# A change to a kernel

A Trainium2 kernel in raw Bass. Each change is traced through the code before it is run; then its result is given, and at the end why.

## The inputs

From the reference program:

~~~python
kernel_name = 'mk_hybrid_d4_jaxref_r8_c36e2b'
~~~

The reference program's inputs, by name, type and shape:

~~~text
L0_attn_a_hidden_states: float32 [2, 1024, 128]
L0_attn_a_Wq: float32 [128, 128]
L0_attn_a_Wk: float32 [128, 128]
L0_attn_a_Wv: float32 [128, 128]
L0_attn_a_Wb: float32 [4, 128]
L0_attn_a_conv_q_w: float32 [128, 4]
L0_attn_a_conv_k_w: float32 [128, 4]
L0_attn_a_conv_v_w: float32 [128, 4]
L0_attn_a_fir_short_filt: float32 [4, 32, 5]
L0_attn_a_fir_long_filt: float32 [4, 32, 64]
L0_attn_a_gate_W1: float32 [128, 144]
L0_attn_a_gate_b1: float32 [128]
L0_attn_a_gate_W2: float32 [4, 128]
L0_attn_a_gate_b2: float32 [4]
L0_attn_a_gate_copy_bias: float32 [4]
L0_attn_a_gate_log_temp: float32 [4]
L0_attn_a_o_norm_w: float32 [32]
L0_attn_a_Wo: float32 [128, 128]
L0_attn_b_W_in: float32 [512, 128]
L0_attn_b_conv_w: float32 [256, 4]
L0_attn_b_conv_b: float32 [256]
L0_attn_b_W_x: float32 [40, 256]
L0_attn_b_W_dt: float32 [256, 8]
L0_attn_b_b_dt: float32 [256]
L0_attn_b_A_log: float32 [256, 16]
L0_attn_b_D: float32 [256]
L0_attn_b_W_out: float32 [128, 256]
L0_ffn_ln_g: float32 [128]
L0_ffn_ln_b: float32 [128]
L0_ffn_abel_w: float32 [128, 128]
L0_ffn_abel_b: float32 [128]
L0_ffn_gate_w_moe: float32 [128, 8]
L0_ffn_gate_b_moe: float32 [8]
L0_ffn_w1: float32 [8, 128, 512]
L0_ffn_b1: float32 [8, 512]
L0_ffn_w2: float32 [8, 512, 128]
L0_ffn_b2: float32 [8, 128]
L0_ffn_gens: float32 [3, 128, 128]
L0_ffn_mix_w: float32 [256, 1]
L0_ffn_mix_b: float32 [1]
L1_attn_a_Wq: float32 [128, 128]
L1_attn_a_Wk: float32 [128, 128]
L1_attn_a_Wv: float32 [128, 128]
L1_attn_a_Wo: float32 [128, 128]
L1_attn_b_w_qk: float32 [128, 128]
L1_attn_b_w_v: float32 [128, 128]
L1_attn_b_w_out: float32 [128, 128]
L1_attn_b_b_out: float32 [128]
L1_attn_b_rotations: float32 [16, 8, 4]
L1_ffn_w1_w: float32 [512, 128]
L1_ffn_w1_s: float32 [512]
L1_ffn_w2_w: float32 [512, 128]
L1_ffn_w2_s: float32 [512]
L1_ffn_h1_w: float32 [512, 512]
L1_ffn_h1_s: float32 [512]
L1_ffn_h2_w: float32 [512, 512]
L1_ffn_h2_s: float32 [512]
L1_ffn_w3_w: float32 [128, 512]
L1_ffn_w3_s: float32 [128]
L2_attn_a_mu0: float32 [128]
L2_attn_a_W_x0: float32 [160, 128]
L2_attn_a_W_x2: float32 [128, 160]
L2_attn_a_x_bias: float32 [5, 128]
L2_attn_a_W_r: float32 [64, 128]
L2_attn_a_W_w1: float32 [64, 128]
L2_attn_a_W_w2: float32 [64, 64]
L2_attn_a_b_w2: float32 [64]
L2_attn_a_W_k: float32 [64, 128]
L2_attn_a_W_v: float32 [128, 128]
L2_attn_a_W_g: float32 [128, 128]
L2_attn_a_bonus: float32 [4, 16]
L2_attn_a_gn_weight: float32 [128]
L2_attn_a_gn_bias: float32 [128]
L2_attn_a_W_o: float32 [128, 128]
L2_attn_b_WQ: float32 [128, 128]
L2_attn_b_WK: float32 [128, 128]
L2_attn_b_WV: float32 [128, 128]
L2_ffn_router_w: float32 [128, 16]
L2_ffn_wg_r: float32 [16, 128, 32]
L2_ffn_wu_r: float32 [16, 128, 32]
L2_ffn_wd_r: float32 [16, 32, 128]
L2_ffn_wg_s: float32 [2, 128, 64]
L2_ffn_wu_s: float32 [2, 128, 64]
L2_ffn_wd_s: float32 [2, 64, 128]
L3_attn_a_queries_weight: float32 [128, 128]
L3_attn_b_Wq: float32 [128, 128]
L3_attn_b_bq: float32 [128]
L3_attn_b_Wk: float32 [128, 128]
L3_attn_b_bk: float32 [128]
L3_attn_b_Wv: float32 [128, 128]
L3_attn_b_bv: float32 [128]
L3_attn_b_Wo: float32 [128, 128]
L3_attn_b_bo: float32 [128]
L3_ffn_Wg: float32 [128, 8]
L3_ffn_W1: float32 [8, 128, 512]
L3_ffn_b1: float32 [8, 512]
L3_ffn_W2: float32 [8, 512, 128]
L3_ffn_b2: float32 [8, 128]
~~~

## The kernel

This version passes the check below. Parts that the changes do not touch are left out, as marked.

~~~python
from contextlib import ExitStack, contextmanager
import numpy as np
import concourse.bass as bass
from concourse import mybir
F32 = mybir.dt.float32
BF16 = mybir.dt.bfloat16
U32 = mybir.dt.uint32
ALU = mybir.AluOpType
ACT = mybir.ActivationFunctionType
AX = mybir.AxisListType
P = 128
D = 128
BATCH = 2
SEQ = 1024
# ... lines 15 to 56 left out
        return scope.enter_context(self.nc.sbuf_tensor(f"{name}_{self.buffers}", shape, dt))
LOG_AND_EXP = 6
def load_log_and_exp(nc):
# ... lines 60 to 66 stand in the diff
        if beside is not None:
            @block.gpsimd
            def _(pool):
                beside(pool, Link(pool, pool_own))
        @block.tensor
        def _(pe):
            def center(b):
                nc.tensor.matmul(PS[:, b, :], k.center_mat[:, :], src[:, blk(b)], start=True, stop=True).then_inc(centered, 1)
# ... lines 75 to 79 left out
            variance(0)
            center(2)
            variance(1)
# ... lines 83 to 88 stand in the diff
                act.wait_ge(centered, b + 1)
                nc.scalar.activation(sq[:, blk(b)], PS[:, b, :], ACT.Square).then_inc(squared, 1)
            def root(b):
                act.wait_ge(var_ready, b + 1)
                nc.scalar.activation(rstd[:, blk(b)], PS[:, 4 + b, :], ACT.Ln, bias=k.eps_col[:, 0:1]).then_inc(log_done, 1)
                act.wait_ge(log_done, b + 1)
# ... lines 95 to 102 left out
            if gain is not None:
                for b in range(NBLK):
                    act.wait_ge(scaled, b + 1)
                    nc.scalar.activation(dst[:, blk(b)], dst[:, blk(b)], ACT.Identity, scale=gain, bias=shift)
        @block.vector
        def _(dve):
            for b in range(NBLK):
                dve.wait_ge(root_done, b + 1)
                nc.vector.tensor_tensor(dst[:, blk(b)], PS[:, b, :], rstd[:, blk(b)], ALU.mult).then_inc(scaled, 1)
def layernorm_twice(k, src, once, twice, gain, shift, beside=None):
    nc, PS = k.nc, k.PS
    sq, rstd, tiny = k.lnA, k.rstd2, k.tiny_col
    TB = BLK // P
    with stage(nc, "mean_ready", "centered", "squared", "var_ready", "std_ready", "rstd_ready", "spread_ready", "scaled_twice", "scaled_once", "pool_own") as (block, mean_ready, centered, squared, var_ready, std_ready, rstd_ready, spread_ready, scaled_twice, scaled_once, pool_own):
        if beside is not None:
            @block.gpsimd
            def _(pool):
                beside(pool, Link(pool, pool_own))
        @block.tensor
        def _(pe):
# ... lines 123 to 133 left out
            for b in range(NBLK):
                nc.tensor.matmul(PS[:, b, :], k.mean_mat[:, :], src[:, blk(b)], start=True, stop=True).then_inc(mean_ready, 1)
# ... lines 136 to 141 left out
        def _(act):
# ... lines 143 to 149 left out
            def gained(b):
                act.wait_ge(scaled_twice, b + 1)
                nc.scalar.activation(twice[:, blk(b)], twice[:, blk(b)], ACT.Identity, scale=gain, bias=shift)
# ... lines 153 to 161 left out
        def _(dve):
            def center(b):
                dve.wait_ge(mean_ready, b + 1)
                nc.vector.tensor_tensor(once[:, blk(b)], src[:, blk(b)], PS[:, b, :], ALU.subtract).then_inc(centered, 1)
# ... lines 166 to 187 left out
def l3_ffn(k):
    nc, PS, W = k.nc, k.PS, k.W
# ... lines 190 to 192 left out
    with ExitStack() as st:
# ... lines 194 to 199 left out
        R, HALF, LOW = sb("mr_r", [P, 2, NTILE]), sb("mr_half", [P, 2, NTILE]), sb("mr_low", [P, 2, NTILE])
# ... lines 201 to 230 left out
        layernorm(k, k.X, k.XN, beside=tables)
        with stage(nc, "cleared", "logits_ready", "shifted", "exp_done", "picked", "ranked", "counted", "in_tile", "in_place", "named", "numbered", "found", "placed", "turned", "rows_copied",
                   "rows_stored", "x_turned", "x_copied", "hid_ready", "hid_done", "y_ready", "y_taken",
                   "diag_made", "block_0", "block_1", "block_2", "block_3", "mixed", "own_d") as (
                       block, cleared, logits_ready, shifted, exp_done, picked, ranked, counted, in_tile, in_place, named, numbered, found, placed, turned, rows_copied,
# ... lines 236 to 239 left out
            def _(sp):
                for b in range(NBLK):
                    sp.wait_ge(rows_copied, b + 1)
# ... lines 243 to 270 left out
            def _(pe):
# ... lines 272 to 294 left out
                mm.then_inc(logits_ready, 1)
                for b in range(NBLK):
                    for j in range(TB):
# ... lines 298 to 303 stand in the diff
                    for t in range(NTILE - 1):
                        mm = nc.tensor.matmul(rank[:, t + 1:NTILE, :], ALL[:, :], OH[:, q, t:t + 1, :].to_broadcast([P, NTILE - 1 - t, E]), start=False, stop=(t == NTILE - 2))
                    mm.then_inc(ranked, 1)
                    if q == 0:
# ... lines 308 to 313 stand in the diff
                    pe.wait_ge(numbered, q + 1)
                    for t in range(NTILE):
# ... lines 316 to 322 stand in the diff
                    if e + 1 < E:
                        turn(e + 1)
                    hidden(e)
# ... lines 326 to 331 stand in the diff
                        for q in range(2):
                            mm = nc.tensor.matmul(PS[:, b, blk(j, P)], YG[:, q, TB * b + j, :], DG[:, q, TB * b + j, :], start=(q == 0), stop=(q == 1))
                    mm.then_inc(mixed, 1)
            @block.scalar
            def _(act):
                for b in range(NBLK):
                    act.wait_ge(turned, b + 1)
                    nc.scalar.activation(XT[:, TB * b:TB * b + TB, :].rearrange("p a b -> p (a b)"), PS[:, 1 + b, :], ACT.Identity).then_inc(rows_copied, 1)
# ... lines 340 to 437 left out
def expm_product(k):
    nc, PS, g = k.nc, k.PS, k.W["L0_ffn_gens"]
    ORDER, SQ = 12, 4
# ... lines 441 to 443 left out
    with ExitStack() as st:
# ... lines 445 to 452 left out
        with stage(nc, "g2_ready", "g2_copied", "g4_ready", "g4_copied", "g3_ready", "summed", "horner", "square_ready", "square_copied", "last_ready", "last_copied", "turn_ready", "turn_copied", "own_d") as (block, g2_ready, g2_copied, g4_ready, g4_copied, g3_ready, summed, horner, square_ready, square_copied, last_ready, last_copied, turn_ready, turn_copied, own_d):
            @block.tensor
            def _(pe):
# ... lines 456 to 479 left out
                last = T[(SQ - 1) % 2]
                for m in range(3):
                    s = 1 if m == 0 else 0
                    mm = nc.tensor.matmul(PS[:, 0, blk(m, P)], last[:, 1 - s, m, :], last[:, s, m, :], start=True, stop=True)
# ... lines 484 to 534 left out
def l0_ffn(k):
    nc, PS, W = k.nc, k.PS, k.W
# ... lines 537 to 545 left out
    with ExitStack() as st:
# ... lines 547 to 594 left out
        layernorm_twice(k, k.X, XL, k.XN, W["L0_ffn_ln_g"], W["L0_ffn_ln_b"], beside=tables)
        with stage(nc, "logits_ready", "parted", "gated", "picked", "ranked", "counted", "in_tile", "in_place", "named", "numbered", "found", "placed", "stepped", "turned", "rows_copied",
                   "rows_stored", "abel_ready", "abel_done", "w1_copied", "x_turned", "x_copied", "hid_ready", "hid_done", "y_ready", "y_taken",
                   "diag_made", "block_0", "block_1", "block_2", "block_3", "moe_ready", "moe_copied", "rot_ready", "differed", "mix_ready", "own_d") as (
                       block, logits_ready, parted, gated, picked, ranked, counted, in_tile, in_place, named, numbered, found, placed, stepped, turned, rows_copied,
# ... lines 600 to 603 left out
            def _(sp):
                for b in range(NBLK):
                    sp.wait_ge(rows_copied, b + 1)
# ... lines 607 to 627 left out
            def _(pe):
                def abel(b):
                    pe.wait_ge(rows_copied, b + 1)
# ... lines 631 to 686 left out
                for q in range(2):
                    rank = PS[:, 5 + q, 0:NTILE * E].rearrange("p (t e) -> p t e", e=E)
                    nc.tensor.matmul(rank, UPTO[:, :], OH[:, q, :, :], start=True, stop=False)
                    for t in range(NTILE - 1):
# ... lines 691 to 697 stand in the diff
                    pe.wait_ge(numbered, q + 1)
                    for t in range(NTILE):
                        pe.wait_ge(in_place, NTILE * q + t + 1)
                        mm = nc.tensor.matmul(whose, INPLACE[:, q, t, :], PAYLOAD[:, q, t, :, :], start=(q == 0 and t == 0), stop=(q == 1 and t == NTILE - 1))
                mm.then_inc(found, 1)
# ... lines 703 to 708 stand in the diff
                turn(2)
                steps[1] = hidden(1)
# ... lines 711 to 714 left out
                    output(n - 2, steps[n - 2])
                output(TILES - 2, steps[TILES - 2])
# ... lines 717 to 722 stand in the diff
                mixture(2)
                rotate(1)
# ... lines 725 to 732 left out
            def _(act):
# ... lines 734 to 736 left out
                for b in range(NBLK):
                    act.wait_ge(turned, b + 1)
                    nc.scalar.activation(XT[:, TB * b:TB * b + TB, :].rearrange("p a b -> p (a b)"), PS[:, 1 + b, :], ACT.Identity).then_inc(rows_copied, 1)
# ... lines 740 to 885 left out
def l1_ffn(k):
    nc, PS, W = k.nc, k.PS, k.W
    C = 4
    layernorm(k, k.X, k.XN)
    with ExitStack() as st:
        S, HA, HB, G = (k.sbuf(st, "l1f_" + n, [P, C, BLK], F32) for n in ("S", "HA", "HB", "G"))
        UP_BANK = (5, 6, 7, 4)
        with stage(nc, "s_ready", "s_done", "up_ready", "a_done", "h1_ready", "h1_done", "h2_ready", "h2_done", "y_ready", "added") as (block, s_ready, s_done, up_ready, a_done, h1_ready, h1_done, h2_ready, h2_done, y_ready, added):
            @block.tensor
            def _(pe):
# ... lines 896 to 925 left out
                for b in range(NBLK):
                    gates(b)
                    if b:
                        third(b - 1)
                    ups(b)
# ... lines 931 to 936 stand in the diff
                    for c in range(C):
                        act.wait_ge(s_ready, C * b + c + 1)
                        if b:
# ... lines 940 to 975 left out
def l2_ffn(k):
    nc, PS, W = k.nc, k.PS, k.W
# ... lines 978 to 980 left out
    with ExitStack() as st:
# ... lines 982 to 992 left out
        def layer_constants(pool, own):
# ... lines 994 to 997 left out
        layernorm(k, k.X, k.XN, beside=layer_constants)
# ... lines 999 to 1147 left out
HG = 4
NT = SEQ // P
def zero_bank(nc, k, bank):
    return nc.tensor.matmul(k.PS[:, bank, :], k.zeros16[:, 0:P], k.zeros16[:, :], start=True, stop=False, skip_group_check=True)
# ... lines 1152 to 1154 left out
def head_attention(k, pre, causal):
    nc, PS, W = k.nc, k.PS, k.W
    HALF = NT // 2
    if causal:
# ... lines 1159 to 1167 left out
    if causal:
        place = {j: n for n, j in enumerate((3, 2, 1, 0))} , {j: n for n, j in enumerate((0, 7, 1, 6, 2, 5, 3, 4))}
        second.sort(key=lambda piece: (piece[0], place[piece[0]][piece[1]]))
    G1, G2, NX, UNITS = len(first), len(second), 12, 4 * BATCH
    N1, N2 = HG * G1, HG * G2
    opens = [min(y for y in range(G2) if second[y][0] == h) for h in range(2)]
    closes = [max(y for y in range(G2) if second[y][0] == h) for h in range(2)]
    cuts = [[i for i in range(NT) if (i == j if causal else abs(i - j) == 1) and c <= i * P < e] for h, j, c, e in second]
    masks_first = lambda x: [j for j in range(first[x][1] // P, first[x][2] // P) if (j == first[x][0] if causal else j != first[x][0])]
# ... lines 1177 to 1179 left out
    SLOPES = 6 if causal else 0
# ... lines 1181 to 1186 left out
    head_first = lambda x, t: 2 * ((t if causal else t + x) % 2) + t // 2
    asked_by = lambda slot: -(-slot * N1 // N2)
    SPLIT_AT, NORM_AT = ((2, 6), (4, 8)) if causal else ((2, 5), (4, 6))
    head_second = lambda t: 2 * (1 - t % 2) + t // 2
    with ExitStack() as st:
# ... lines 1192 to 1201 left out
        if causal:
# ... lines 1203 to 1224 left out
        with ExitStack() as early:
# ... lines 1226 to 1231 left out
            if causal:
# ... lines 1233 to 1235 left out
            def layer_constants(pool, own):
# ... lines 1237 to 1251 left out
                if causal:
# ... lines 1253 to 1255 left out
            def slope_table(pool, own):
# ... lines 1257 to 1265 left out
                for n in range(3):
                    own(pool.tensor_scalar(SLR[:, n, :], SH[:, n, :], RM[:, n:n + 1], None, ALU.mult))
# ... lines 1268 to 1274 stand in the diff
                    m = 2 * b
                    queue.wait_ge(mid_done, m + 1)
# ... lines 1277 to 1282 left out
                def _(pe):
                    for b in range(NBLK):
                        for side in range(2):
                            m = 2 * b + side
                            if m >= 6:
                                pe.wait_ge(rest_done, m - 5)
                            nc.tensor.matmul(PS[:, m % 6, :], W[pre + ("Wk" if side else "Wq")], k.XN[:, blk(b)], start=True, stop=True).then_inc(proj, 1)
                        if b >= 2:
                            pe.wait_ge(v_out, b - 1)
# ... lines 1292 to 1297 stand in the diff
                        act.wait_ge(rest_done, m + 1)
                        nc.scalar.activation(CUT3[:, m % 4, 1, :], REST[:, m % 2, :], ACT.Identity).then_inc(mid_done, 1)
                    def store(m):
# ... lines 1301 to 1306 left out
                    for m in range(2 * NBLK):
# ... lines 1308 to 1310 left out
                        nc.scalar.activation(CUT3[:, m % 4, 0, :], PS[:, m % 6, :], ACT.Identity, bias=0.0 if causal else W[pre + ("bk" if m % 2 else "bq")]).then_inc(high_done, 1)
# ... lines 1312 to 1318 left out
                def _(dve):
# ... lines 1320 to 1322 left out
                    def rest(m):
# ... lines 1324 to 1326 left out
                        if causal:
                            nc.vector.tensor_tensor(REST[:, m % 2, :], PS[:, m % 6, :], CUT3[:, m % 4, 0, :], ALU.subtract).then_inc(rest_done, 1)
                        else:
                            nc.vector.scalar_tensor_tensor(out=REST[:, m % 2, :], in0=PS[:, m % 6, :], scalar=W[pre + ("bk" if m % 2 else "bq")], in1=CUT3[:, m % 4, 0, :], op0=ALU.add, op1=ALU.subtract).then_inc(rest_done, 1)
                    def take_values(b):
                        dve.wait_ge(v_proj, b + 1)
                        src = PS[:, 6 + b % 2, :].rearrange("p (t h d) -> p t h d", t=HALF, h=16)
                        out = V1[:, HALF * b:HALF * b + HALF, :, 1:9]
                        if causal:
                            nc.vector.tensor_copy(out, src).then_inc(v_out, 1)
                        else:
                            bv = W[pre + "bv"].rearrange("p (h d) -> p h d", h=16).unsqueeze(1).to_broadcast([P, HALF, 16, 8])
                            nc.vector.tensor_tensor(out, src, bv, ALU.add).then_inc(v_out, 1)
# ... lines 1340 to 1354 left out
                def _(pool):
# ... lines 1356 to 1359 left out
                    if causal:
# ... lines 1361 to 1368 left out
        with stage(nc, "s_ready", "s_maxed", "padded", "m_turned", "own_d", "m_split", "st_ready", "exp_done", "pv_done",
                   "ot_done", "o_turned", "rec_done", "normed", "gathered", "oc_done", "y_ready", "y_added") as (
                block, s_ready, s_maxed, padded, m_turned, own_d, m_split, st_ready, exp_done, pv_done,
# ... lines 1372 to 1374 left out
            def _(pe):
# ... lines 1376 to 1386 left out
                def score(u, x, t):
                    n = N1 * u + HG * x + t
                    i, c, e = first[x]
                    lane, g = divmod(head_first(x, t), EACH)
                    if x == 0 and t == 0:
                        pe.wait_ge(LOADED[u % 3], 16 * LOADS * (u // 3 + 1))
                        pe.wait_ge(PLACED, 16 * LANES * (3 if causal else 1))
                        if causal:
                            pe.wait_ge(SLOPED[u % 3], 16 * HG * (u // 3 + 1))
                    if n >= 3:
                        pe.wait_ge(s_maxed, n - 2)
# ... lines 1398 to 1401 left out
                def mask(bank, at, kind, lane):
                    rows = lane_rows(lane, 64)
                    for half, eye, above in ((lane, k.identb, ABOVE), (1 - lane, EYE2, OTHER)):
                        a, b = (64 * half, P) if kind == 0 else (0, 64 + 64 * half)
                        mm = nc.tensor.matmul(PS[:, bank, at + a:at + b], eye[rows, :], above[rows, kind, a:b], start=False, stop=True, skip_group_check=True)
                    return mm
                def score_masks(u, x, t):
                    n = N1 * u + HG * x + t
# ... lines 1410 to 1433 left out
                def values(u, x):
# ... lines 1435 to 1440 left out
                    for g in range(HG):
                        mm = nc.tensor.matmul(PS[32 * g:32 * g + 9, 6, c - BLK * h:e - BLK * h], V1[:, NT * (u // 4) + j, HG * (u % 4) + g, :], PT[:, (G2 * u + x) % SLOTS, g, 0:e - c],
                                              start=False, stop=(x == closes[h]), skip_group_check=True)
# ... lines 1444 to 1463 left out
                for p in range(UNITS + 2):
                    for x in range(NX):
# ... lines 1466 to 1488 left out
                                turned_masks(p - 1, x, t)
                        if 1 <= p <= UNITS and 1 <= x <= G2:
# ... lines 1491 to 1496 stand in the diff
                    act.wait_ge(pv_done, G2 * u + closes[h] + 1)
                    if u:
# ... lines 1499 to 1526 left out
            if causal:
# ... lines 1528 to 1556 left out
            def _(dve):
                own = Link(dve, own_d)
                def maxima(u, x):
                    i, c, e = first[x]
                    for t in range(HG):
                        n, g = N1 * u + HG * x + t, head_first(x, t)
                        dve.wait_ge(s_ready, n + 1)
                        sc = PS[:, n % 3, 0:e - c]
                        best = MP[:, u % 2, c // BLK if causal else 0, i, g:g + 1]
                        nc.vector.tensor_reduce(best, sc, AX.X, ALU.max).then_inc(s_maxed, 1)
                def pad(u, h):
                    dve.wait_ge(s_maxed, N1 * u + (N1 if h else HG * HALF))
                    out = NM[:, h, :, :].rearrange("p g i -> p i g")
                    m = MP[:, u % 2, :, HALF * h:HALF * h + HALF, :]
                    if causal and h:
# ... lines 1572 to 1591 left out
                def add(b, h):
                    dve.wait_ge(y_ready, 2 * b + h + 1)
                    xb = k.X[:, SEQ * b + BLK * h:SEQ * b + BLK * h + BLK]
                    if causal:
# ... lines 1596 to 1623 left out
def l2b(k):
    nc, PS, W = k.nc, k.PS, k.W
# ... lines 1626 to 1632 left out
    UNITS, SLOTS = len(units), 3
    with ExitStack() as st:
# ... lines 1635 to 1645 left out
        def layer_constants(pool, own):
# ... lines 1647 to 1650 left out
        layernorm(k, k.X, k.XN, beside=layer_constants)
# ... lines 1652 to 1678 left out
        with stage(nc, "scores", "zeroed", "best_done", "own_d", "cut_done", "rows_turned", "rows_ready", "st_ready", "exp_done", "summed", "pv_done", "sum_ready", "log_done", "inverse_done", "scaled", "added") as (
                block, scores, zeroed, best_done, own_d, cut_done, rows_turned, rows_ready, st_ready, exp_done, summed, pv_done, sum_ready, log_done, inverse_done, scaled, added):
# ... lines 1681 to 1685 left out
            def _(pe):
# ... lines 1687 to 1697 left out
                def turn_maxima(u):
                    pe.wait_ge(cut_done, u + 1)
                    if u:
                        pe.wait_ge(log_done, u - 1)
                    nc.tensor.matmul(PS[0:96, MISC, 0:P], CUT[:, :], k.identb[:, :], start=True, stop=True).then_inc(rows_turned, 1)
                def score_turned(u, x):
# ... lines 1704 to 1709 left out
                    nc.tensor.matmul(out, KT[:, blk(s * NT + j, P)], QT[:, s * SEQ + c:s * SEQ + e], start=True, stop=False, skip_group_check=True)
                    nc.tensor.matmul(out, ONES[:, :], ROWS[:, u % 2, :, :].rearrange("p t q -> p (t q)")[:, c - BLK * h:e - BLK * h], start=False, stop=True, skip_group_check=True)
                    for i in range(c // P, e // P):
                        part = PS[:, turned_bank(n), i * P - c:(i + 1) * P - c]
                        if i == j:
                            nc.tensor.matmul(part, ABOVE[:, :], k.identb[:, :], start=False, stop=True, skip_group_check=True)
                        mm = nc.tensor.matmul(part, Z[:, u % 2, i - HALF * h, blk(j, P)], k.identb[:, :], start=False, stop=True, skip_group_check=True)
                    mm.then_inc(st_ready, 1)
                def values(u, x):
# ... lines 1719 to 1722 left out
                    nc.tensor.matmul(PS[:, out_bank(u), c - BLK * h:e - BLK * h], V[:, s * NT + j, :], PT[:, n % SLOTS, 0:e - c], start=(x == 0), stop=(x == len(given[u]) - 1), skip_group_check=True).then_inc(pv_done, 1)
# ... lines 1724 to 1727 left out
                last = lambda u: len(given[u]) - 1
                for p in range(UNITS + 1):
# ... lines 1730 to 1732 left out
                    if p >= 2:
                        values(p - 2, last(p - 2))
# ... lines 1735 to 1747 left out
                values(UNITS - 1, last(UNITS - 1))
                spread_sums(UNITS - 1)
            @block.scalar
            def _(act):
# ... lines 1752 to 1758 left out
                def inverse(u):
# ... lines 1760 to 1762 left out
                    nc.scalar.activation(INV[:, u % 2, :], PS[:, MISC, :], ACT.Ln, scale=128.0).then_inc(log_done, 1)
                    act.wait_ge(log_done, u + 1)
# ... lines 1765 to 1852 left out
def l3a(k):
    nc, PS, W = k.nc, k.PS, k.W
    with ExitStack() as st:
# ... lines 1856 to 1860 left out
        S = sb("l3a_s", [P, P])
        TRI, HB, CMASK, RMASK = sb("l3a_tri", [P, P]), sb("l3a_hb", [P, P]), sb("l3a_cmask", [P, 4, P]), sb("l3a_rmask", [P, 4])
        def layer_constants(pool, own):
# ... lines 1864 to 1876 left out
        layernorm(k, k.X, k.XN, beside=layer_constants)
        with stage(nc, "km_done", "proj", "q_done", "xm_done", "scored", "masked", "summed", "s_done", "out_ready", "added") as (block, km_done, proj, q_done, xm_done, scored, masked, summed, s_done, out_ready, added):
            @block.tensor
            def _(pe):
# ... lines 1881 to 1895 left out
                def earlier(c):
# ... lines 1897 to 1899 left out
                    nc.tensor.matmul(PS[:, 7, blk(c % 4, P)], S[:, :], QC[:, c % 4, :], start=True, stop=False, skip_group_check=True)
                def outer(c):
                    nc.tensor.matmul(PS[:, 6, 0:P], XT[:, c % 4, :], XT[:, c % 4, :], start=(c % NT == 0), stop=True, skip_group_check=True).then_inc(summed, 1)
                def values(c):
                    pe.wait_ge(masked, 2 * c + 2)
                    pe.wait_ge(xm_done, c + 1)
                    for s in range(4):
                        for g in range(4):
                            rows = slice(32 * g, 32 * g + 32)
                            mm = nc.tensor.matmul(PS[rows, 7, blk(c % 4, P)], XM[:, c % 4, s, rows], PT[:, c % 2, g, s, :], start=False, stop=(s == 3), skip_group_check=True)
# ... lines 1910 to 1977 left out
def l0b(k):
    nc, PS, W = k.nc, k.PS, k.W
    NS, R = 16, 8
    ROWS, UNITS = R + 2 * NS, BATCH * NS
    pre = "L0_attn_b_"
    with ExitStack() as st:
# ... lines 1984 to 1988 left out
        A = sb("mb_a", [P, 2, NS])
        SELC = sb("mb_selc", [ROWS, NS, P])
# ... lines 1991 to 1998 left out
        b_rows = nc.dram_tensor("mb_rows", (NS, NTOK), F32).ap()
        wide = lambda a: PS[:, a:a + 2, :].rearrange("p a b -> p (a b)")
        def layer_constants(pool, own):
            own(pool.memset(SELC[:, :, :], 0.0))
            own(pool.affine_select(out=SELC[:, :, :], in_=SELC[:, :, :], compare_op=ALU.not_equal, fill=1.0, base=-(R + NS), pattern=[[-1, NS], [0, P]], channel_multiplier=1))
            for s in range(BATCH):
                own(pool.memset(U[:, s, :, 0:3], 0.0))
        layernorm(k, k.X, k.XN, beside=layer_constants)
        with stage(nc, "u_ready", "z_ready", "u_kept", "tapped", "z_done", "conv_done", "uc_done", "x_ready", "x_kept", "dt_ready", "abs_done", "exp_done", "ln_done", "rect_done", "dt_done", "b_stored", "own_a", "own_d") as (
# ... lines 2008 to 2010 left out
            def _(sp):
                for b in range(NBLK):
                    sp.wait_ge(x_kept, b + 1)
                    sp.dma_start(b_rows[:, blk(b)], XD[R:R + NS, blk(b)]).then_inc(b_stored, 16)
                sp.wait_ge(b_stored, 16 * NBLK)
            @block.tensor
            def _(pe):
# ... lines 2018 to 2024 left out
                    for h in range(2):
                        nc.tensor.matmul(PS[:, 4 * (b % 2) + 2 + h, :], W[pre + "W_in"][:, blk(2 + h, P)], k.XN[:, blk(b)], start=True, stop=True).then_inc(z_ready, 1)
# ... lines 2027 to 2032 stand in the diff
                    mm.then_inc(x_ready, 1)
                def widen(b):
# ... lines 2035 to 2043 left out
                narrow(0)
                for b in range(1, NBLK):
# ... lines 2046 to 2051 stand in the diff
                    s, at = place(b)
                    for h in range(2):
                        act.wait_ge(u_ready, 2 * b + h + 1)
# ... lines 2055 to 2132 left out
        with stage(nc, "spread_0", "spread_1", "spread_2", "spread_3", "c_ready", "a_done", "bu_done", "scanned", "hc_done", "y_added", "y_kept", "d_done", "gated", "out_ready", "own_d") as (
# ... lines 2134 to 2136 left out
            def _(sp):
                for u in range(UNITS):
                    s, n = u // NS, u % NS
# ... lines 2140 to 2143 left out
            def _(pool):
                for u in range(UNITS):
                    pool.wait_ge(spread[u % 4], 16 * (u // 4 + 1))
                    for h in range(2):
# ... lines 2148 to 2150 left out
                        pool.tensor_tensor(BU[:, m % 3, :], DU[:, u // NS, h, :], BS[u % 4], ALU.mult).then_inc(bu_done, 1)
            @block.tensor
            def _(pe):
                def lines(u):
                    s, n = u // NS, u % NS
# ... lines 2156 to 2158 left out
                def add(u, h):
                    m, n = 2 * u + h, u % NS
                    pe.wait_ge(hc_done, m + 1)
                    if u == NS:
                        pe.wait_ge(y_kept, h + 1)
                    for t in range(2):
                        mm = nc.tensor.matmul(PS[:, 2 * h + t, :], k.ident[:, :], HC[:, m % 3, blk(t)], start=(n == 0), stop=(n == NS - 1))
                    mm.then_inc(y_added, 1)
                def out(s):
                    pe.wait_ge(gated, 2 * s + 2)
                    for t in range(2):
                        for h in range(2):
# ... lines 2171 to 2182 stand in the diff
            @block.scalar
            def _(act):
                for u in range(UNITS):
                    s, n = u // NS, u % NS
                    for h in range(2):
# ... lines 2188 to 2191 left out
                        if m == 2 * NS:
                            for g in range(2):
                                act.wait_ge(y_added, 2 * NS - 1 + g)
# ... lines 2195 to 2227 left out
def l2a(k):
    nc, PS, W = k.nc, k.PS, k.W
    DK, HEADS, VG = 16, 4, 8
    GROUPS = P // VG
    UNITS, SPREADS = BATCH * GROUPS, BATCH * HEADS
    PER_HEAD = GROUPS // HEADS
    KINDS = 5
    pre = "L2_attn_a_"
    with ExitStack() as st:
# ... lines 2237 to 2254 left out
        SQ, RS = (rows(2 * i, 2).rearrange("p (a n) -> p a n", a=2) for i in range(2))
        v_rows = nc.dram_tensor("rw_v_rows", (P, NTOK), F32).ap()
        wide = lambda a: PS[:, a:a + 2, :].rearrange("p a b -> p (a b)")
        def layer_constants(pool, own):
# ... lines 2259 to 2272 left out
        layernorm(k, k.X, k.XN, beside=layer_constants)
        with stage(nc, "dx_done", "xx0_done", "xp_ready", "xp_done", "mu_ready", "mixed", "xx_done", "p_ready", "p_kept", "w2_ready", "e_done", "d_done", "ruk_done", "ho_ready", "vb_done", "stored") as (
# ... lines 2275 to 2326 left out
            def _(act):
# ... lines 2328 to 2334 left out
                def keep(b):
                    for n, (dst, m, curve) in enumerate(((T64[:, b % 2, :], 64, ACT.Tanh), (RD[0:64, blk(b)], 64, ACT.Identity), (KT[:, blk(b)], 64, ACT.Identity), (V[:, blk(b)], P, ACT.Identity), (G[:, blk(b)], P, ACT.Identity))):
# ... lines 2337 to 2340 left out
                        nc.scalar.activation(dst, PS[0:m, 4 + at % 2, :], curve).then_inc(p_kept, 1)
# ... lines 2342 to 2401 left out
        with stage(nc, "spread_0", "spread_1", "spread_2", "spread_3", "k_ready", "k_kept", "d_ready", "r_ready", "kv_done", "scanned", "sr_done", "o_added", "o_kept", "g_done", "own_d") as (
# ... lines 2403 to 2421 left out
            def _(pe):
                def lines(g, bank, part, src, ready):
                    s, h = g // HEADS, g % HEADS
                    for t in range(2):
                        mm = nc.tensor.matmul(PS[:, bank + t, :], SEL[part, h, :], src[:, s * SEQ + t * BLK:s * SEQ + (t + 1) * BLK], start=True, stop=True)
# ... lines 2427 to 2455 left out
                for u in range(UNITS):
                    g = u // PER_HEAD
                    last = u % PER_HEAD == PER_HEAD - 1 and g + 1 < SPREADS
                    if last:
# ... lines 2460 to 2462 left out
                    if last and g + 2 < SPREADS:
# ... lines 2464 to 2502 left out
        with stage(nc, "centered", "squared", "var_ready", "log_done", "root_done", "normed", "gated", "y_ready", "added") as (
                block, centered, squared, var_ready, log_done, root_done, normed, gated, y_ready, added):
            @block.tensor
            def _(pe):
                def variance(b):
                    pe.wait_ge(squared, b + 1)
                    if b >= 2:
                        pe.wait_ge(log_done, b - 1)
# ... lines 2511 to 2525 left out
            def _(act):
# ... lines 2527 to 2531 left out
                def root(b):
# ... lines 2533 to 2535 left out
                    nc.scalar.activation(RS[:, b % 2, :], PS[:, 4 + b % 2, :], ACT.Ln, bias=k.eps_col[:, 0:1]).then_inc(log_done, 1)
                    act.wait_ge(log_done, b + 1)
# ... lines 2538 to 2561 left out
def l0a(k):
    nc, PS, W = k.nc, k.PS, k.W
# ... lines 2564 to 2571 left out
    with ExitStack() as st:
# ... lines 2573 to 2604 left out
        M, G, S = KB, Q, KK
# ... lines 2606 to 2616 left out
        def layer_constants(pool, own):
# ... lines 2618 to 2621 left out
            def corner(dst, src):
                for h in range(4):
                    own(pool.tensor_copy(dst[blk(h, 32), :], src[blk(h, 32), blk(h, 32)]))
# ... lines 2625 to 2641 left out
        layernorm(k, k.X, k.XN, beside=layer_constants)
        with stage(nc, "exp_done", "taps_spread", "p_ready", "in_done", "beta_done", "v_done", "tap_done", "silu_done", "squared", "sum_ready", "log_done", "root_done", "norm_done", "own_d") as (block, exp_done, taps_spread, p_ready, in_done, beta_done, v_done, tap_done, silu_done, squared, sum_ready, log_done, root_done, norm_done, own_d):
# ... lines 2644 to 2692 left out
            def _(act):
# ... lines 2694 to 2705 left out
                def silu(u):
                    for n, dst in enumerate((Q[:, blk(u)], KK[:, blk(u)])):
                        act.wait_ge(tap_done, CONVS * u + 6 + n + 1)
                        nc.scalar.activation(dst, dst, ACT.Silu).then_inc(silu_done, 1)
                def square(u):
                    for n, src in enumerate((Q, KK)):
# ... lines 2712 to 2714 left out
                        nc.scalar.activation(SQ2[:, n, :], src[:, blk(u)], ACT.Square).then_inc(squared, 1)
                def root(u):
# ... lines 2717 to 2719 left out
                    for n in range(2):
                        act.wait_ge(sum_ready, 2 * u + n + 1)
                        nc.scalar.activation(ROOT[:, n, :], PS[:, u % 2 * 4 + n, :], ACT.Ln, bias=eps6[:, 0:1]).then_inc(log_done, 1)
                    for n in range(2):
                        act.wait_ge(log_done, 2 * u + n + 1)
# ... lines 2725 to 2741 left out
            def _(dve):
                own = Link(dve, own_d)
                def conv(u):
                    w = W[pre + "conv"]
                    for j in range(4):
                        for n, dst in enumerate((Q[:, blk(u)], KK[:, blk(u)])):
                            at = u % 2 * BLK + j
                            x = QI[:, u // 2, n, at:at + BLK]
                            if j == 0:
                                dve.wait_ge(in_done, 2 * u + n + 1)
                                nc.vector.tensor_scalar(dst, x, w[:, n, 0:1], None, ALU.mult).then_inc(tap_done, 1)
                            else:
                                dve.wait_ge(tap_done, CONVS * u + 2 * (j - 1) + n + 1)
                                nc.vector.scalar_tensor_tensor(out=dst, in0=x, scalar=w[:, n, j:j + 1], in1=dst, op0=ALU.mult, op1=ALU.add).then_inc(tap_done, 1)
# ... lines 2756 to 2808 left out
        with stage(nc, "made", "fixed", "copied", "turned", "window_done", "slot0_in", "slot1_in", "slot2_in", "slot3_in", "ks_ready", "s_done", "o_taken", "fir_ready", "fir_done", "stored0", "stored1", "back_in") as (block, made, fixed, copied, turned, window_done, slot0_in, slot1_in, slot2_in, slot3_in, ks_ready, s_done, o_taken, fir_ready, fir_done, stored0, stored1, back_in):
# ... lines 2810 to 2841 left out
            def _(pe):
# ... lines 2843 to 2882 left out
                def corrections(n):
# ... lines 2884 to 2888 left out
                    for b in range(2):
                        for h in rows:
                            mm = nc.tensor.matmul(carried(n)[h, b, :, :], U[h, chunk(b, n)], KA[h, :, chunk(b, n)], start=(b == 0), stop=(n == 0), skip_group_check=True)
                    return mm
                def chain(n):
                    pe.wait_ge(s_done, n)
                    for b in range(2):
                        for h in rows:
                            mm = nc.tensor.matmul(carried(n)[h, b, :, :], S[h, chunk(b, n)], KBQ[h, :, chunk(b, n)], start=False, stop=True, skip_group_check=True)
# ... lines 2898 to 3016 left out
        SQ, AB = POWERS[:, 0], POWERS[:, 1]
# ... lines 3018 to 3027 left out
        with stage(nc, "sq_here", "sq_done", "s_ready", "t_ready", "t_copied", "sta_copied", "sta_done", "st_done", "h_ready", "summed", "h_done", "l_ready", "lt_done", "turned", "shifted", "exp_done", "w_done", "b_ready", "wt_done", "x_ready", "x_taken", "o_done", "o2_done", "r_ready", "ln_done", "rr_done", "or_done", "y_ready", "y_done", "own_d") as (block, sq_here, sq_done, s_ready, t_ready, t_copied, sta_copied, sta_done, st_done, h_ready, summed, h_done, l_ready, lt_done, turned, shifted, exp_done, w_done, b_ready, wt_done, x_ready, x_taken, o_done, o2_done, r_ready, ln_done, rr_done, or_done, y_ready, y_done, own_d):
            t64 = lambda x: x.rearrange("p (b t) -> p b t", t=64)
            TILES = BLK // P
            SPREADS = 3
# ... lines 3032 to 3207 left out
            def _(dve):
# ... lines 3209 to 3230 left out
                def shift(u):
# ... lines 3232 to 3281 left out
                shift(0)
                sums(3)
                shift(1)
                shift(2)
                shift(3)
# ... lines 3287 to 3303 left out
def l1b(k):
    nc, PS, W = k.nc, k.PS, k.W
    pre = "L1_attn_b_"
    NHEAD, NHASH, NBIN, HALF = 8, 8, 16, NT // 2
    ROUND = 1.5 * 2.0 ** 29
    UNITS, ITEMS, OWN_SLOTS = 2 * BATCH, HG * NT, 4
    MROW = 96
    with ExitStack() as st:
# ... lines 3312 to 3315 left out
        chunks = nc.dram_tensor("ls_chunks", (2 * BATCH, 2, 16, SEQ), BF16).ap()
# ... lines 3317 to 3339 left out
        with ExitStack() as early:
# ... lines 3341 to 3345 left out
            SQ, KN, RW = sb("ls_sq", [P, BLK]), sb("ls_kn", [P, BLK]), sb("ls_rw", [P, BLK])
# ... lines 3347 to 3350 left out
            def layer_constants(pool, own):
# ... lines 3352 to 3380 left out
            layernorm(k, k.X, k.XN, beside=layer_constants)
            with stage(nc, "q_ready", "q_done", "v_ready", "v_kept", "r_ready", "eq_done", "coded", "cd_done", "oh_done", "turned", "oht_kept", "squared", "sum_ready", "clamped", "root_done", "rk_done", "rk_wide", "spread_ready",
# ... lines 3383 to 3387 left out
                def _(pe):
                    def queries(b):
                        if b:
                            pe.wait_ge(rest_done, 2 * b - 1)
# ... lines 3392 to 3441 left out
                def _(act):
# ... lines 3443 to 3448 left out
                    def high(m, src):
                        if m >= 4:
                            act.wait_ge(STORED[m % 4], 48)
                        nc.scalar.activation(CUT3[:, m % 4, 0, :], src, ACT.Identity).then_inc(high_done, 1)
                    def mid(m):
                        act.wait_ge(rest_done, m + 1)
# ... lines 3455 to 3526 left out
                def _(dve):
                    own = Link(dve, own_d)
                    def rest(m, src):
# ... lines 3530 to 3532 left out
                        nc.vector.tensor_tensor(REST[:, m % 2, :], src, CUT3[:, m % 4, 0, :], ALU.subtract).then_inc(rest_done, 1)
# ... lines 3534 to 3544 left out
                    for T in range(NTILE + HALF):
# ... lines 3546 to 3560 left out
                        if T >= HALF:
                            m = 2 * b - 1
                            if T % HALF == 0:
                                dve.wait_ge(spread_ready, b)
                                if b >= 2:
                                    dve.wait_ge(rest_done, m - 1)
# ... lines 3567 to 3591 left out
        with stage(nc, "scanned", "base_ready", "based", "val_done", "bin_ready", "rows_ready", "rows_done", "away", "kh_done", "shifted", "qh_done", "s_ready", "pen_done", "s_free", "m_turned", "m_split",
# ... lines 3593 to 3600 left out
            def _(pe):
# ... lines 3602 to 3625 left out
                def score(u, x):
# ... lines 3627 to 3644 left out
                    nc.tensor.matmul(PS[:, bank + i // HALF, blk(i % HALF, P)], I200[:, :], SELF[:, :], start=False, stop=True, skip_group_check=True).then_inc(s_ready, 1)
# ... lines 3646 to 3840 left out
            def _(sp):
# ... lines 3842 to 3849 left out
                def spread_chunks(u, pair):
                    sp.wait_ge(CHUNKED[pair], 16 * u)
                    for hh in range(2):
                        src = chunks[u, pair, 8 * hh:8 * hh + 8, :].unsqueeze(1).to_broadcast([8, NBIN, SEQ])
                        sp.dma_start(KH[:, u % 2, 2 * pair + hh, :], src).then_inc(SPREAD[2 * (u % 2) + pair], 16)
# ... lines 3855 to 4046 left out
    k.zeros16 = sb("zeros16", [P, BLK], BF16)
# ... lines 4048 to 4082 left out
        k.X = k.sbuf(st, "X", [P, NTOK])
        k.XN = k.sbuf(st, "XN", [P, NTOK])
        k.lnA = k.sbuf(st, "lnA", [P, NTOK])
        k.ffn_place = k.sbuf(st, "ffn_place", [P, FFN_COLS])
        k.PS = st.enter_context(nc.psum_tensor("PS", [P, 8, BLK], F32))
# ... lines 4088 to 4188 left out
    bank = np.zeros((P, P, P), np.float32)
# ... lines 4190 to 4230 left out
~~~

## The check

Each version is built for the chip and then run in the instruction-level simulator with its race detector on. The run must end, and the outputs must be finite and agree with the reference within bounds. A version can fail by a data race, a semaphore race, a deadlock, NaN or inf, wrong values, a read of memory that it has not written, or a refusal by the build. The simulator fills memory that was never written with NaN and refuses most reads of bytes that still belong to an earlier tile. The race detector takes semaphore waits and drains, with what follows from them, as order. Queue order serves between TensorE's matmuls and transposes, except in the row-tile case below; on another engine it does not order a compute instruction's write after an earlier compute instruction's read, whatever the distance. It also counts as data races, when nothing orders them, two engines on one PSUM bank and 32-partition quadrant, reads included; two matmuls from different row tiles of one tiling mode into one bank and quadrant; and two Pool instructions in which different Q7 cores both read or both write the same 16 partitions, the cores being counted from each operand's start partition. A wait on an engine's compute instruction covers its earlier compute instructions. Most reads of SBUF or PSUM bytes last written under another tensor's name are refused, padding included.

## Change 1, to the kernel above

~~~diff
--- before.py
+++ after.py
@@ -60,7 +60,10 @@
     nc.scalar.add_instruction(mybir.InstLoadActFuncSet(act_func_set_id=LOG_AND_EXP, name=nc.get_next_instruction_name()))
 def turned_spread(nc, out, cols, ident):
     return nc.tensor.matmul(out, cols, ident, start=True, stop=True)
-def layernorm(k, src, dst, gain=None, shift=None, beside=None):
+def keep_pe_busy(k, bank, products, start=True):
+    for _ in range(products):
+        k.nc.tensor.matmul(k.PS[:, bank, :], k.zeros16[:, 0:P], k.zeros16[:, :], start=start, stop=start, skip_group_check=True)
+def layernorm(k, src, dst, gain=None, shift=None, beside=None, linger=6):
     nc, PS = k.nc, k.PS
     sq, rstd = k.lnA, k.lnA
     with stage(nc, "centered", "squared", "var_ready", "log_done", "root_done", "scaled", "pool_own") as (block, centered, squared, var_ready, log_done, root_done, scaled, pool_own):
@@ -83,6 +86,8 @@
             center(3)
             variance(2)
             variance(3)
+            pe.wait_ge(log_done, 1)
+            keep_pe_busy(k, 4, linger)
         @block.scalar
         def _(act):
             def square(b):
@@ -298,6 +303,7 @@
                         mm = nc.tensor.transpose(PS[:, 1 + b, blk(j, P)], k.XN[:, blk(TB * b + j, P)], k.ident[:, :])
                     mm.then_inc(turned, 1)
                 for q in range(2):
+                    keep_pe_busy(k, 5 + q, 9 if q else 4)
                     pe.wait_ge(picked, q + 1)
                     rank = PS[:, 5 + q, 0:NTILE * E].rearrange("p (t e) -> p t e", e=E)
                     nc.tensor.matmul(rank, UPTO[:, :], OH[:, q, :, :], start=True, stop=False)
@@ -308,6 +314,8 @@
                         for t in range(NTILE):
                             mm = nc.tensor.matmul(PS[:, 7, 0:E], ALL[:, :], OH[:, 0, t, :], start=(t == 0), stop=(t == NTILE - 1))
                         mm.then_inc(counted, 1)
+                pe.wait_ge(rows_copied, 1)
+                keep_pe_busy(k, 1, 20)
                 whose = PS[:, 0, 0:2 * TILES].rearrange("p (a b) -> p a b", b=TILES)
                 for q in range(2):
                     pe.wait_ge(named, q + 1)
@@ -316,7 +324,9 @@
                         pe.wait_ge(in_place, NTILE * q + t + 1)
                         mm = nc.tensor.matmul(whose, INPLACE[:, q, t, :], PAYLOAD[:, q, t, :, :], start=(q == 0 and t == 0), stop=(q == 1 and t == NTILE - 1))
                 mm.then_inc(found, 1)
+                keep_pe_busy(k, 1, 12)
                 turn(0)
+                keep_pe_busy(k, 1, 6)
                 turn(1)
                 hidden(0)
                 for e in range(1, E):
@@ -326,6 +336,7 @@
                     output(e - 1)
                 output(E - 1)
                 pe.wait_ge(diag_made, 1)
+                keep_pe_busy(k, 3, 36)
                 for b in range(NBLK):
                     pe.wait_ge(back[b], 32)
                     for j in range(TB):
@@ -691,7 +702,9 @@
                         mm = nc.tensor.matmul(rank[:, t + 1:NTILE, :], ALL[:, :], OH[:, q, t:t + 1, :].to_broadcast([P, NTILE - 1 - t, E]), start=False, stop=(t == NTILE - 2))
                     mm.then_inc(ranked, 1)
                 abel(0)
+                keep_pe_busy(k, 2, 6)
                 abel(1)
+                keep_pe_busy(k, 3, 6)
                 whose = PS[:, 0, 0:2 * TILES].rearrange("p (a b) -> p a b", b=TILES)
                 for q in range(2):
                     pe.wait_ge(named, q + 1)
@@ -703,6 +716,7 @@
                 abel(2)
                 abel(3)
                 pe.wait_ge(stepped, 1)
+                keep_pe_busy(k, 6, 10)
                 turn(0)
                 turn(1)
                 steps = {0: hidden(0)}
@@ -717,6 +731,7 @@
                 output(TILES - 1, steps[TILES - 1])
                 pe.wait_ge(diag_made, 1)
                 pe.wait_ge(y_taken, TILES)
+                keep_pe_busy(k, 4, 30)
                 mixture(0)
                 mixture(1)
                 rotate(0)
@@ -931,6 +946,7 @@
                     first(b)
                     second(b)
                 third(NBLK - 1)
+                keep_pe_busy(k, 0, 3)
             @block.scalar
             def _(act):
                 def silu(b):
@@ -1268,7 +1284,7 @@
                 own(pool.tensor_tensor(SLR[:, 0, :], SLR[:, 0, :], SLR[:, 1, :], ALU.add))
                 own(pool.tensor_tensor(SLR[:, 0, :], SLR[:, 0, :], SLR[:, 2, :], ALU.add))
                 own(pool.tensor_copy(SLT[0:SLOPES, :, :], SLR[0:SLOPES, 0, :].unsqueeze(2).to_broadcast([SLOPES, 16, SEQ // 8])))
-            layernorm(k, k.X, k.XN, beside=layer_constants)
+            layernorm(k, k.X, k.XN, beside=layer_constants, linger=12 if causal else 6)
             with stage(nc, "proj", "v_proj", "high_done", "rest_done", "mid_done", "low_done", "v_out", "made") as (
                     block, proj, v_proj, high_done, rest_done, mid_done, low_done, v_out, made):
                 def store_queries(queue, b, stored):
@@ -1292,6 +1308,8 @@
                         for t in range(HALF):
                             mm = nc.tensor.matmul(PS[:, 6 + b % 2, blk(t, P)], k.XN[:, blk(HALF * b + t, P)], W[pre + "Wv"], start=True, stop=True)
                         mm.then_inc(v_proj, 1)
+                    pe.wait_ge(rest_done, 3)
+                    keep_pe_busy(k, 2, 68 if causal else 44)
                 @block.scalar
                 def _(act):
                     def mid(m):
@@ -1491,6 +1509,8 @@
                             values(p - 1, x - 1)
                     if 1 <= p <= UNITS and G2 == NX:
                         values(p - 1, G2 - 1)
+                pe.wait_ge(s_maxed, N1 * UNITS)
+                keep_pe_busy(k, 0, 3)
             @block.scalar
             def _(act):
                 def take_output(u, h):
@@ -2027,6 +2047,8 @@
                 def narrow(b):
                     s, at = place(b)
                     pe.wait_ge(tapped, 2 * min(b + 3, NBLK))
+                    if b == 0:
+                        keep_pe_busy(k, 0, 20)
                     pe.wait_ge(uc_done, 2 * (b + 1))
                     for h in range(2):
                         mm = nc.tensor.matmul(PS[0:ROWS, 4 * (b % 2), :], W[pre + "W_x"][:, h, :], UC[:, s, h, at], start=(h == 0), stop=(h == 1))
@@ -2046,6 +2068,7 @@
                     narrow(b)
                     widen(b - 1)
                 widen(NBLK - 1)
+                keep_pe_busy(k, 0, 28)
             @block.scalar
             def _(act):
                 def take(b):
@@ -2171,12 +2194,18 @@
                             mm = nc.tensor.matmul(PS[:, 4 + 2 * s + t, :], W[pre + "W_out"][:, h, :], UC[:, s, h, blk(t)], start=(h == 0), stop=(h == 1))
                         mm.then_inc(out_ready, 1)
                 lines(0)
+                keep_pe_busy(k, 0, 24)
                 for u in range(UNITS):
                     add(u, 0)
+                    last = u % NS == NS - 1
+                    if not last:
+                        keep_pe_busy(k, 0, 6, start=False)
                     if u + 1 < UNITS:
                         pe.wait_ge(hc_done, 2 * u + 2)
                         lines(u + 1)
                     add(u, 1)
+                    if not last:
+                        keep_pe_busy(k, 2, 3, start=False)
                 pe.wait_ge(hc_done, 2 * UNITS)
                 out(0)
                 out(1)
~~~

### Trace

**1. The hunks in order.**
- Helper: `keep_pe_busy` issues `products` matmuls of `zeros16[:, 0:P]` by `zeros16[:, :]` over one whole bank, with `start=start, stop=start` and no semaphore.
- `layernorm`: after `variance(3)`, a wait on `log_done` at 1, then `linger` products on bank 4.
- `l3_ffn`: 4 and 9 products on banks 5 and 6 before `picked`; a `rows_copied` wait, then 20 on bank 1; 12 and 6 on bank 1 around `turn(0)`; 36 on bank 3 before the mixture.
- `l0_ffn`: 6 on bank 2 after `abel(0)`, 6 on bank 3 after `abel(1)`, 10 on bank 6 before `turn(0)`, 30 on bank 4 before `mixture(0)`.
- `l1_ffn`: 3 on bank 0 after `third(NBLK - 1)`.
- `head_attention`: `linger` 12 or 6; 68 or 44 on bank 2 after `rest_done` 3; 3 on bank 0 after the last `s_maxed`.
- `l0b`: 20 and 28 on bank 0 in the first stage; 24 on bank 0, then accumulating zeros on banks 0 and 2 in the second.

**2. Legality of the product.** `zeros16` is `[P, BLK]` in BF16, so the stationary operand is 128 by 128 and the moving one 128 by 512. The output is 512 fp32, 2 KiB, one bank. `zero_bank` already uses the same operands. The line that clears `zeros16` is left out. The operands are legal.

**3. `layernorm`, bank 4.** Does anything still need bank 4? `variance(0)` fills `PS[:, 4, :]`, and `root(0)` reads it with `ACT.Ln` and increments `log_done`. The wait at 1 therefore follows that read. The Vector multiply reads `PS[:, b, :]`, banks 0 to 3. `root(1)` to `root(3)` read banks 5 to 7. Changing 6 products to 12 touches no other bank. Bank 4 is free at that point.

**4. `l3_ffn`, banks 5, 6 and 1.** Banks 5 and 6 are written before `picked`. The transposes use `PS[:, 1 + b]`, banks 1 to 4, and the count uses bank 7. The logits bank is left out, so nothing can be said about it. The next wait is `pe.wait_ge(rows_copied, 1)`, and bank 1 is exactly what the `b = 0` copy `PS[:, 1 + b, :]` reads before its increment. That pairing is correct: bank 1 needs count 1. The banks of `turn`, `hidden` and `output` are left out, which leaves the later products on banks 1 and 3 undecided.

**5. `l0_ffn`, bank 2 after `abel(0)`.** Who reads bank 2 here? The Scalar engine runs
`act.wait_ge(turned, b + 1)` and then `nc.scalar.activation(XT[...], PS[:, 1 + b, :], ACT.Identity).then_inc(rows_copied, 1)`.
- For `b = 0` it reads bank 1 and `rows_copied` becomes 1.
- For `b = 1` it reads bank 2 and `rows_copied` becomes 2.
- For `b = 2` it reads bank 3 and `rows_copied` becomes 3.
- For `b = 3` it reads bank 4 and `rows_copied` becomes 4.

The TensorE side starts each `abel(b)` with `pe.wait_ge(rows_copied, b + 1)`. Thus `abel(0)` waits for 1, which covers bank 1 only. Next comes `keep_pe_busy(k, 2, 6)`, a write of bank 2, which needs count 2. The wait for 2 stands in `abel(1)`, behind these products.

The same shift recurs: `abel(1)` waits for 2, then `keep_pe_busy(k, 3, 6)` writes bank 3, whose reader reaches its increment at count 3.

**6. Does another wait close it?** Could the rank loop order the `b = 1` copy? Its printed lines are `UPTO` and `ALL` products over `OH` into banks 5 and 6, closing with `ranked`; they show no `rows_copied` wait. `OH` follows the picking, and nothing printed makes that depend on the second copy. `whose` and its `named` and `in_place` waits come after `abel(1)`. A hidden wait inside `abel(0)` would have to reach count 2 or a later Scalar instruction, and the printed `b + 1` says otherwise. Lines 631 to 686 are left out and are not guessed at.

The Trainium skill's PSUM page states that TensorE writing a bank and quadrant while ScalarE reads it raises a collision which the hardware does not arbitrate, and that synchronization must go by bank and quadrant. All four quadrants are shared here. If the copy comes late, zeros also replace the turned rows of block 1. On the printed lines the pair is unordered.

**7. `l0_ffn`, the rest.** Bank 6 is filled after `found` and a `stepped` wait; bank 6 held rank 1, and the `named` and `in_place` waits for `q = 1` stand before it. Bank 4 is filled after `pe.wait_ge(y_taken, TILES)`, so every expert output has been taken. Neither shows a printed conflict.

**8. `l1_ffn`.** `UP_BANK` is 5, 6, 7, 4. The bank of `third` is left out, so bank 0 there cannot be decided.

**9. `head_attention`.** With `m % 6` and `m` from 0 to 7, bank 2 is used by `m = 2` only. Its readers are the high cut and `rest(2)`, which subtracts that cut and brings `rest_done` to 3; `pe.wait_ge(rest_done, 3)` closes it. Values use banks 6 and 7. At the end, `s_maxed` at `N1 * UNITS` covers every `PS[:, n % 3, ...]` maximum, bank 0 included.

**10. `l0b`.** `narrow(0)` waits `tapped` 6, so three blocks' taps are done before bank 0 is overwritten; the output is then opened with `start=(h == 0)`. In the second stage `add(u, 0)` accumulates in banks 0 and 1, and `start=False` products add zero to bits already set. At `u = 15` and `u = 31`, `last` skips them, so the `y_added` readers at 31 and 32 meet no trailing product. At `u = 16`, `y_kept` is waited for inside `add` before the products. The sums stay intact. The unprinted target of `widen` leaves the 28 products undecided.

**11. Weighing.** The strongest finding is step 5: bank 2 is written after a wait for `rows_copied` 1 while its Scalar reader signals 2, and bank 3 repeats the error. The other printed places close, or hide their banks. The forecast is a PSUM data race in `l0_ffn`, reported on ordering even where timing would spare the values; a hidden wait inside `abel` is the main way it could pass.

Verdict before the run: it fails with a data race (chance of passing: 27 in 100).

### Result

The version failed with a data race.

~~~text
PsumBankConflict: PSUM bank conflict (core 0): PE WRITE(PS) and the earlier Activation READ(PS) both use PSUM bank 2, partitions 0-31, and nothing orders them: the earlier instruction is Activation instruction #203 and engine PE is only synchronized with Activation instructions through #202.
Prior Instruction I-7143 : ACT Activation wait:S[turned]>=2 out=[dt.float32@mx_t_83_set+512:[[2048, 128], [1, 512]]] in=[dt.float32@PS_set+1024:[[4096, 128], [1, 512]], 0, 1, 0] func=ActivationFunctionType.Identity  update:S[rows_copied]++1
Current Instruction I-5278 :  PE Matmult out=[dt.float32@PS_set+1024:[[4096, 128], [1, 512]]] in=[dt.bfloat16@zeros16_21_set:[[512, 128], [1, 512]], dt.bfloat16@zeros16_21_set:[[512, 128], [1, 128]]] start_tensor_calc=True stop_tensor_calc=True tile_size=(128, 128) tile_position=(0, 0) 
~~~

## Trying a fix

Step 5 found this fault. Activation #203, I-7143, waits for turned 2 and reads PS+1024, bank 2, before raising rows_copied to 2. Matmult I-5278 is from keep_pe_busy(k, 2, 6), covered only through #202. A repair needs rows_copied 2 there and, for the same slip, 3 before bank 3.

~~~diff
--- before.py
+++ after.py
@@ -703,6 +703,8 @@
                     mm.then_inc(ranked, 1)
                 abel(0)
+                pe.wait_ge(rows_copied, 2)
                 keep_pe_busy(k, 2, 6)
                 abel(1)
+                pe.wait_ge(rows_copied, 3)
                 keep_pe_busy(k, 3, 6)
                 whose = PS[:, 0, 0:2 * TILES].rearrange("p (a b) -> p a b", b=TILES)
~~~

Each product now follows the Scalar read of its own bank. The wait for 2 only comes forward from abel(1). The wait for 3 comes forward across the whose products, so it needs the block 2 transposes issued earlier; they likely are, as in l3_ffn, but lines 631 to 686 are left out. Banks hidden in abel, turn, hidden or third could still conflict with other added products. Passing is likely. Chance of passing: 87 in 100.

The patched version passed the check.

With the two waits the simulator reports no conflict on bank 2 or bank 3; no run tested the wait for 2 without the wait for 3, so the need for the latter rests on the printed lines. The patched version was not run on a chip. The patch cures the fault with no more order than each bank needs, and every added product stays. That the block 2 transposes come earlier was a guess at left-out lines; the pass shows no deadlock. The hunks in other stages passed together, and no run tested one alone.

## Why change 1 failed

The deciding rule, given by the message and the Trainium skill's PSUM page, is that two engines on one bank and quadrant must be ordered. Before the change, the printed lines put no bank 2 write between `abel(0)` and the wait in `abel(1)`. The page says the hardware neither arbitrates nor stalls, and colliding reads mostly return wrong data, so a chip is exposed whenever the copy overlaps. Neither version was run on a chip.

The trace in hindsight. The forecast was right, by the real cause. Steps 5 and 6 decided it, and the recount agrees.

The message settles that no hidden wait in `abel(0)` covers count 2. The bank 3 fault was not named by the message; in the patched version the wait for 3 covers it. Steps 4, 8 and 10 left banks undecided on left-out lines; the patched version shows those products draw no objection in the simulator.

To carry over. When filler matmuls are inserted between waits that count per-bank copies, check that a wait before each one, directly or by what follows from it, covers the copy that reads that very bank, since the wait for it may stand in the next call.
